# A change to a kernel

A Trainium2 kernel in raw Bass. Each change is traced through the code before it is run; then its result is given, and at the end why.

## The inputs

From the reference program:

~~~python
kernel_name = 'mk_flamingo_gated_d2_seqx_r8_b63ef2'
~~~

The reference program's inputs, by name, type and shape:

~~~text
x: float32 [8, 256, 256]
ctx_2048: float32 [8, 64, 256]
g_xattn: float32 [2]
g_ffn: float32 [2]
L0_xattn_Wq: float32 [256, 256]
L0_xattn_Wg: float32 [256, 256]
L0_xattn_bg: float32 [256]
L0_xattn_Wkv: float32 [512, 256]
L0_xattn_Wo: float32 [256, 256]
L0_ffn_router_w: float32 [8, 256]
L0_ffn_w_gate: float32 [8, 256, 176]
L0_ffn_w_up: float32 [8, 256, 176]
L0_ffn_w_down: float32 [8, 176, 256]
L0_ffn_sw_gate: float32 [256, 704]
L0_ffn_sw_up: float32 [256, 704]
L0_ffn_sw_down: float32 [704, 256]
L0_ffn_shared_gate_w: float32 [256]
L1_xattn_Wq: float32 [256, 256]
L1_xattn_bq: float32 [256]
L1_xattn_Wkv: float32 [256, 512]
L1_xattn_bkv: float32 [512]
L1_xattn_Wp: float32 [256, 256]
L1_xattn_bp: float32 [256]
L1_ffn_router_w: float32 [16, 256]
L1_ffn_gate_w: float32 [16, 176, 256]
L1_ffn_up_w: float32 [16, 176, 256]
L1_ffn_down_w: float32 [16, 256, 176]
L1_ffn_shared_gate_w: float32 [704, 256]
L1_ffn_shared_up_w: float32 [704, 256]
L1_ffn_shared_down_w: float32 [256, 704]
L1_ffn_se_gate_w: float32 [1, 256]
~~~

## The kernel

This version passes the check below. Parts that the changes do not touch are left out, as marked.

~~~python
import math
from contextlib import ExitStack
import concourse.bass as bass
from concourse import mybir
F32 = mybir.dt.float32
F16 = mybir.dt.float16
I16 = mybir.dt.int16
I32 = mybir.dt.int32
U32 = mybir.dt.uint32
ACT = mybir.ActivationFunctionType
ALU = mybir.AluOpType
AX = mybir.AxisListType.X
P = 128
D = 256
C = D // P
HEADS, HD = 16, 16
MAGIC = 1.5 * 2.0 ** 23
SW = 256.0
# ... lines 19 to 25 left out
        self.sem, self.start = sem, start
def gated_flamingo(nc, a, out):
    T = a["x"].shape[0]
    NT = T // P
    CTX = a["ctxT"].shape[1]
    NB = 8
    TB = T // NB
# ... lines 33 to 42 left out
    E = (a["gu0"].shape[0], a["gu1"].shape[0])
# ... lines 44 to 50 left out
    with ExitStack() as ctx:
        def sb(name, shape, dt=F32):
            return ctx.enter_context(nc.sbuf_tensor("sb_" + name, shape, dt))
        def sem(name):
            return ctx.enter_context(nc.semaphore(name))
        PS = ctx.enter_context(nc.psum_tensor("PS", [P, 8, 512], F32))
        x_sb = sb("x_sb", [P, NT, D])
        idf = sb("idf", [P, P])
# ... lines 59 to 71 left out
        rw = [sb(f"rw{l}", [P, 2, C, E[l] + 1], F16) for l in range(2)]
# ... lines 73 to 84 left out
        xnT = sb("xnT", [P, 2, C, T], F16)
        KV = xnT[:, :, :, :].rearrange("p h c t -> p h (c t)").rearrange(
            "p h (b m k e) -> p h b m k e", b=NB, m=C, k=2)
        xnf = sb("xnf", [P, NT, D])
# ... lines 89 to 97 left out
        nmr = sb("nmr", [P, NT])
# ... lines 99 to 101 left out
        mv = sb("mv", [P, NT, 2])
# ... lines 103 to 105 left out
        rstd = sb("rstd", [P, NT])
        wk1 = sb("wk1", [P, 4, 512])
        wkh = sb("wkh", [P, 8, 512], F16)
        w0_as_f32 = wa0[:, :, :, :].rearrange("p h c n -> p (h c n)").bitcast(F32)
        xn32 = xnT[:, :, :, :].rearrange("p h c t -> p (h c t)").bitcast(F32)
        low32 = reg32[:, 6144:half // 2].rearrange("p (r n) -> p r n", n=512)
        lg = sb("lg", [P, NT, 17])
        LO_ROW = 32
        bgh32 = lg[:, :, :].rearrange("p t e -> p (t e)")[:, 0:D // 2]
# ... lines 115 to 132 left out
        expert_k = sb("expert_k", [P, NT, 8], U32)
        past_f = sb("past_f", [1, 2, 4])
        past_i = sb("past_i", [1, 2, 4], I32)
# ... lines 136 to 141 stand in the diff
        ld_x = sem("ld_x"); ld_ctx = sem("ld_ctx"); ld_w0 = sem("ld_w0"); ld_w1 = sem("ld_w1")
        ld_small = sem("ld_small"); ld_rw = sem("ld_rw")
        hi_done = sem("hi_done"); lo_done = sem("lo_done")
# ... lines 145 to 151 left out
        stats_ready = sem("stats_ready"); rstd_ready = sem("rstd_ready")
# ... lines 153 to 164 left out
        def at_least(eng, s, base, n):
            if isinstance(base, int) and base + n <= 0:
                return
            assert isinstance(base, int) or n > 0, "a wait on a register's value has to be positive"
            if isinstance(s, Count):
                s, n = s.sem, n + s.start
            if isinstance(base, int):
                if base + n > 0:
                    eng.wait_ge(s, base + n)
            else:
                eng.wait_ge(s, base + n)
        def meet(eng, n):
            eng.drain().then_inc(phase, 1)
            eng.wait_ge(phase, 3 * n)
        brow32 = xnf[0:LO_ROW + 1, 0:3, :]
        brow_hi = xnf[0:LO_ROW + 1, 4:6, :].rearrange("p t d -> p (t d)").bitcast(F16)[:, 0:3 * D].rearrange("p (n d) -> p n d", d=D)
# ... lines 181 to 201 left out
        def stats(*tiles):
            nc.vector.drain()
            for n, t in enumerate(tiles):
                nc.vector.bn_stats(bst[:, n, :], x_sb[:, t, :])
            nc.vector.drain()
            for n, t in enumerate(tiles):
                nc.vector.bn_aggr(mv[:, t, :], bst[:, n, :])
        def stats_end(first, end):
            nc.vector.drain()
            nc.vector.tensor_scalar(ve[:, first:end], mv[:, first:end, 1], LN_EPS, None, ALU.add).then_inc(stats_ready, 1)
# ... lines 212 to 214 left out
        def mm3(out_, lhs, rhs, more=False, begun=False):
            for c in range(C):
                for n, (i, j) in enumerate(HL):
                    last = nc.tensor.matmul(out_, lhs(i, c), rhs(j, c), start=(c == 0 and n == 0 and not begun),
                                            stop=(c == C - 1 and n == 2 and not more))
            return last
        def bias_rows(out_, rows, skip=False):
            return nc.tensor.matmul(out_, ones_h[:, :], rows, start=False, stop=True, skip_group_check=skip)
        KSH = SFULL + 1
# ... lines 224 to 227 left out
        def both(name, *first):
            s = sem(name)
            return Count(s, 0), Count(s, first[0])
        r_xn = both("r_xn", NT // 2)
        r_xT = both("r_xT", NT // 2)
        r_xh = both("r_xh", NT // 2)
        r_xl = both("r_xl", NT // 2)
        r_lg = both("r_lg", NT // 2)
# ... lines 236 to 241 stand in the diff
        r_wd = both("r_wd", 1)
        r_count = both("r_count", 1)
        r_past = both("r_past", 1)
# ... lines 245 to 278 left out
        high_ld = [Count(s.sem, s.start + 32 * len(range(u, NG[1], XR))) for u, s in enumerate(e_ld[1])]
        c_used = both("c_used", NT)
        xnf_flat = xnf[:, :, :].rearrange("p t d -> p (t d)")
# ... lines 282 to 288 left out
        expert_of = [w0_as_f32[:, 1024:1024 + NS[l] * E[l]].rearrange("p (j e) -> p j e", e=E[l]) for l in range(2)]
# ... lines 290 to 300 left out
        def token_rows(ap, t, n, cols):
            r = t * P + (P if t >= NT // 2 else 0)
            return ap[r:r + n * P, cols].rearrange("(n p) d -> p n d", p=P)
# ... lines 304 to 329 stand in the diff
            nc.tensor.matmul(cnt, tri[:, :], selm[:, :, 0:E[l]], start=True, stop=False, skip_group_check=True)
            for t in range(NT):
                last = nc.tensor.matmul(PS[:, 6, (t + 1) * E[l]:(NT + 1) * E[l]], ones_h[:, :],
                                        selm[:, t:t + 1, 0:E[l]].broadcast_to([P, NT - t, E[l]]),
# ... lines 334 to 340 left out
            if k == TOPK[l] - 1:
                last.then_inc(r_list[l].sem, 1)
        def tiles_pe(pe, l):
# ... lines 344 to 386 stand in the diff
            dve.drain()
            for t in range(NT):
                nc.vector.max(best[:, t, :], lg[:, t, 0:n])
            dve.drain()
            nc.vector.tensor_tensor(ex[:, :, 0:n], lg[:, :, 0:n], bc(best[:, :, 0], n), ALU.subtract).then_inc(r_shift[l].sem, 1)
            for t in range(NT):
                nc.vector.max_index(expert_k[:, t, :], best[:, t, :], lg[:, t, 0:n])
# ... lines 394 to 403 left out
        def best_slots(dve, l):
            n, k_ = E[l], TOPK[l]
# ... lines 406 to 412 left out
        def weights_dve(dve, l):
            n = E[l]
# ... lines 415 to 488 left out
        def list_dve(dve, l):
# ... lines 490 to 497 left out
            nc.vector.tensor_tensor(expert_of[l], bc(texpf[:, 0:n], E[l]),
                                    io[:, 0:E[l]].unsqueeze(1).broadcast_to([P, n, E[l]]), ALU.is_equal)
            if l == 1:
                stores_needed(dve)
        def stores_needed(dve):
            for u in range(2):
                nc.vector.tensor_scalar(past_f[:, u, :], sm[0:1, 5, E[1] - TOPK[1]:E[1]], 0.25, -0.625 - 0.5 * u, ALU.mult, ALU.add)
# ... lines 505 to 524 left out
        def route_part_pe(pe, l, s):
            k_ = TOPK[l]
            if s == CHOICES + 1:
                counts_pe(pe, l)
            elif s == CHOICES + 3:
                tiles_pe(pe, l)
# ... lines 531 to 539 stand in the diff
                t = i * NT // 2
                sp.dma_start(token_rows(xw[l], t, NT // 2, slice(D, PK[l])), ex[:, t:t + NT // 2, 0:E[l]])\
                    .then_inc(wstored[l].sem, 16)
# ... lines 543 to 556 left out
        def out_dma(sp):
            for t in range(NT):
                at_least(sp, c_used[1], 0, t + 1)
                at_least(sp, s_accr[1], 0, t // 4 + 1)
                sp.dma_start(out.rearrange("(t p) d -> t p d", p=P)[t], x_sb[:, t, :]).then_inc(out_done, 16)
# ... lines 562 to 643 left out
        def ffn_pe(pe, l):
# ... lines 645 to 651 left out
            def shared_down(s):
# ... lines 653 to 656 left out
                first = shared_sums(l, s)
# ... lines 658 to 730 left out
        def ffn_act(act, l):
            def shared_silu(s):
# ... lines 733 to 735 left out
                nc.scalar.activation(wk1[0:r, u, :], PS[0:r, 2 * u, :], ACT.Silu, scale=1 / SW).then_inc(s_silu[l].sem, 1)
            def shared_high(s):
# ... lines 738 to 740 left out
                nc.scalar.activation(wkh[0:r, s % HR, :], wk1[0:r, 2 + u, :], ACT.Copy).then_inc(s_hh[l].sem, 1)
            for s in range(HALF + 1):
# ... lines 743 to 748 left out
                if s == 2:
                    nc.scalar.activation(numbers[l], bc(io[:, 0:P], NT), ACT.Copy).then_inc(r_numbers[l].sem, 1)
            def high_x(base, s):
                at_least(act, e_xT[l], base, s + 1)
                nc.scalar.activation(wkh[:, 2 * (s % 2), :], PS[:, 4 + s % 2, :], ACT.Copy).then_inc(e_xh[l].sem, 1)
            def group(base, s):
# ... lines 755 to 757 left out
                if inside(base, s, 0, NG[l]):
                    at_least(act, e_gu[l], base, s + 1)
                    at_least(act, e_h[l], base, s - 1)
                    nc.scalar.activation(wk1[:, u, 0:EG].rearrange("p (n i) -> p n i", n=2), PS[:, 2 * u:2 * u + 2, 0:EI],
                                         ACT.Silu, scale=1 / SW).then_inc(e_silu[l].sem, 1)
                if inside(base, s, 1, NG[l] + 1):
                    at_least(act, e_hT[l], base, s)
                    nc.scalar.activation(wkh[:, 6 - 2 * u, 0:2 * P], PS[:, 6, 0:2 * P], ACT.Copy)
                    nc.scalar.activation(wkh[0:EREM, 6 - 2 * u, 2 * P:4 * P], PS[0:EREM, 6, 2 * P:4 * P],
                                         ACT.Copy).then_inc(e_hh[l].sem, 1)
# ... lines 768 to 778 left out
        def ffn_dve(dve, l):
            n_ = E[l]
            def shared_out(b):
                at_least(dve, s_d[l], 0, (b + 1) * KSH)
                dve.drain()
                first = shared_sums(l, b * KSH)
# ... lines 785 to 826 left out
            def shared_low(s):
# ... lines 828 to 831 left out
                nc.vector.tensor_tensor(low, wk1[0:r, 2 + u, :], wkh[0:r, s % HR, :],
                                        ALU.subtract).then_inc(s_hl[l].sem, 1)
# ... lines 834 to 841 left out
            def low_x(base, s):
                at_least(dve, e_xh[l], base, s + 1)
                nc.vector.tensor_tensor(wkh[:, 2 * (s % 2) + 1, :], PS[:, 4 + s % 2, :], wkh[:, 2 * (s % 2), :],
                                        ALU.subtract).then_inc(e_xl[l].sem, 1)
# ... lines 846 to 851 left out
            def group(base, s):
# ... lines 853 to 862 left out
                if inside(base, s, 1, NG[l] + 1):
# ... lines 864 to 866 left out
                    nc.vector.tensor_tensor(wkh[LOW_AT:LOW_AT + EREM, 6 - 2 * u, 2 * P:4 * P], PS[0:EREM, 6, 2 * P:4 * P],
                                            wkh[0:EREM, 6 - 2 * u, 2 * P:4 * P], ALU.subtract).then_inc(e_hl[l].sem, 1)
# ... lines 869 to 876 left out
            for s in range(HALF, NSH + 3):
# ... lines 878 to 895 left out
                if l == 0 and i in STATS_STEPS:
                    b = STATS_STEPS.index(i)
                    stats(*range(4 * b, 4 * b + 4))
                    if b == 0:
                        stats_end(0, EARLY)
# ... lines 901 to 906 left out
        h_pT = [sem(f"h_pT{u}") for u in range(4)]; h_pv = sem("h_pv")
        o_norm = sem("o_norm"); o_T = sem("o_T"); o_hi = sem("o_hi"); o_lo = sem("o_lo"); o_y = sem("o_y"); o_x = sem("o_x")
        PAIRS = HEADS // 2
        NQ = NT * PAIRS
        AHEAD, BEHIND, LB = 2, 4, 5
        STEPS = NQ + 2 * PAIRS
# ... lines 913 to 915 left out
        GROUPS = NT // 2
        GSTEPS = 2 * PAIRS
        q_row = q_t = xn32[:, 0:2 * D]
        q_hl = xn32[:, 4 * D:6 * D].bitcast(F16).rearrange("p (h n) -> p h n", h=2)
# ... lines 920 to 927 stand in the diff
        h_any = [wk1[:, u // 2, u % 2 * (CTX // 2):(u % 2 + 1) * (CTX // 2)].bitcast(F16) for u in range(6)]
        q_iT = [w.bitcast(F16).rearrange("p (g n) -> p g n", n=P) for w in
                (*(xnf[:, 12 + 2 * u:14 + 2 * u, :].rearrange("p t d -> p (t d)") for u in range(2)), xn32[:, 10 * D:12 * D])]
        h_h = [wkh[:, 2 * u:2 * u + 2].rearrange("p a b -> p (a b)") for u in range(4)] + \
            [xnf[:, 2 * u:2 * u + 2, :].rearrange("p t d -> p (t d)").bitcast(F16) for u in range(4)]
        h_p, h_T = h_h[0::2], h_h[1::2]
        h_count = [p_.bitcast(I16) for p_ in h_p]
        k_store = xnf[:, 4:12, :].rearrange("p t d -> p (t d)").bitcast(F16)
        k_rows = [k_store[:, 8 * P * t:8 * P * (t + 1)] for t in range(KT)]
        kf = xnf[:, 12:16, :].rearrange("p t d -> p (t d)")
        def values_pe_products(pe):
            pe.wait_ge(lo_done, 5)
            for m in range(C):
                last = mm3(PS[:, 6 + m, :], lambda i, c: wkv[:, i, c, D + m * P:D + (m + 1) * P],
# ... lines 942 to 944 left out
        v_rows = [wk1[:, m, 0:CTX // 2].bitcast(F16) for m in range(C)]
        vf = [xnf[:, 8 + 2 * m:10 + 2 * m, :].rearrange("p r d -> p (r d)") for m in range(C)]
# ... lines 947 to 952 left out
        def values_act_weights(act):
            act.wait_ge(p_sv, 1)
            for c in range(C):
                last = nc.scalar.activation(wqp[:, 0, c, D:2 * D], w1v[:, c, 3 * D:4 * D], ACT.Copy,
                                            scale=svw[:, c:c + 1])
            last.then_inc(p_wh, 1)
        def values_act_copies(act):
# ... lines 960 to 962 left out
            for m in range(C):
                nc.scalar.activation(Vi[:, :, m * P:(m + 1) * P], v_bank[:, m], ACT.Copy)
        def values_dve_scales(dve):
# ... lines 966 to 974 left out
            nc.vector.tensor_scalar(svw[:, :], sv[:, :], SW * 128.0, None, ALU.mult).then_inc(p_sv, 1)
# ... lines 976 to 1000 left out
        def keys_act_rows(act, j):
            act.wait_ge(p_k, j + 1)
            nc.scalar.activation(kf[:, 2 * j * D:2 * (j + 1) * D], PS[:, 7, :], ACT.Copy).then_inc(p_kf, 1)
        def keys_dve_scales(dve, j):
# ... lines 1005 to 1013 left out
            nc.vector.tensor_scalar(r_, r_, 1.0 / SW, None, ALU.mult).then_inc(p_ks, 1)
# ... lines 1015 to 1042 left out
        def deviations_dve(dve, n, first, end):
            dve.wait_ge(rstd_ready, n)
# ... lines 1045 to 1071 left out
        def queries_act(act, G):
            at_least(act, q_xT, 0, G + 1)
            at_least(act, q_ps, 0, G)
            nc.scalar.activation(q_hl[:, 0, :], q_bank, ACT.Copy).then_inc(q_xh, 1)
        def query_copies(act, t):
            at_least(act, q_T, 0, t + 1)
            at_least(act, h_qk, 0, 2 * (t - 2) * PAIRS)
            nc.scalar.activation(q_iT[t % 3].rearrange("p g n -> p (g n)"), q_bank.bitcast(F16),
                                 ACT.Copy).then_inc(q_ready, 1)
        def queries_low(dve, G):
            at_least(dve, q_xh, 0, G + 1)
            at_least(dve, q_ps, 0, G)
            nc.vector.tensor_tensor(q_hl[:, 1, :], q_bank, q_hl[:, 0, :], ALU.subtract).then_inc(q_xl, 1)
# ... lines 1085 to 1133 left out
        def attn1_pe(pe):
# ... lines 1135 to 1142 left out
            def weighted(s):
                t, pair = s // PAIRS, s % PAIRS
                wait_transposed(pe, s)
                if pair == 0:
                    at_least(pe, o_norm, 0, t - 1)
                    if t % 2:
                        at_least(pe, o_x, 0, t // 2)
                for h in range(2):
                    head = 2 * pair + h
                    for k in range(KT):
                        last = nc.tensor.matmul(w_bank[t % 2][:, head * HD:(head + 1) * HD],
                                                h_T[s % 4][:, (h * KT + k) * P:(h * KT + k + 1) * P],
                                                Vi[:, k, head * HD:(head + 1) * HD], start=(k == 0), stop=(k == KT - 1))
                last.then_inc(h_pv, 1)
            def output_transposes(o):
                at_least(pe, o_norm, 0, 2 * o + 2)
                at_least(pe, o_x, 0, o)
                for n in range(4):
                    last = nc.tensor.transpose(o_bank[:, n * P:(n + 1) * P], o_n[o % 2][:, n * P:(n + 1) * P], idf[:, :])
                last.then_inc(o_T, 1)
            def project(o, j):
                at_least(pe, o_lo, 0, o + 1)
                out_ = o_bank[:, j * D:(j + 1) * D]
                mm3(out_, lambda i, c: o_hl[:, i, (2 * j + c) * P:(2 * j + c + 1) * P],
                    lambda i, c: wqp[:, i, c, D:2 * D], more=True)
                last = bias_rows(out_, brow[:, BP, :])
                if j == 1:
                    last.then_inc(o_y, 1)
            at_least(pe, s_h[0], 0, NSH)
            pe.wait_ge(p_kpad, 1)
# ... lines 1173 to 1182 stand in the diff
                G = query_step(s, TO_PE)
                if G is not None:
                    queries_pe(pe, G)
# ... lines 1186 to 1193 left out
                if o is not None:
                    output_transposes(o)
                for j in range(2):
# ... lines 1197 to 1203 stand in the diff
                wait_transposed(act, s - 4)
                if s == 2:
                    at_least(act, c_used[0], 0, NT)
                for h in range(2):
                    head = 2 * pair + h
                    at_least(act, h_max, 0, 2 * s + h + 1)
                    nc.scalar.activation(h_count[s % 4][:, h * CTX:(h + 1) * CTX], PS[:, (2 * s + h) % LB, :], ACT.Exp, scale=-1.0, bias=h_nb[u][:, h:h + 1],
                                         accum_out=o_sum[v][:, head:head + 1]).then_inc(h_exp, 1)
            def output_high(o):
                at_least(act, o_T, 0, o + 1)
                at_least(act, o_y, 0, o)
# ... lines 1215 to 1224 stand in the diff
                if G is not None:
                    queries_act(act, G)
                for j in range(2):
                    G = query_step(s, COPIES + 2 * j)
                    if G is not None:
                        query_copies(act, 2 * G + j)
# ... lines 1231 to 1237 stand in the diff
                for h in range(2):
                    at_least(dve, h_qk, 0, 2 * s + h + 1)
                    nc.vector.tensor_scalar(h_any[(2 * s + h) % 6], PS[:, (2 * s + h) % LB, :], LEVELS, None, ALU.add, ALU.min,
                                            accum_out=h_nb[s % 3][:, h:h + 1]).then_inc(h_max, 1)
            def normalised(t):
                at_least(dve, h_pv, 0, (t + 1) * PAIRS)
                at_least(dve, o_T, 0, t // 2 - 1)
                nc.vector.reciprocal(small[:, 4], o_sum[t % 2])
                dve.drain()
                nc.vector.tensor_tensor(o_n[t // 2 % 2][:, t % 2 * D:(t % 2 + 1) * D].rearrange("p (h d) -> p h d", d=HD),
                                        w_bank[t % 2].rearrange("p (h d) -> p h d", d=HD), bc(small[:, 4], HD),
                                        ALU.mult).then_inc(o_norm, 1)
            def output_low(o):
                at_least(dve, o_hi, 0, o + 1)
                at_least(dve, o_y, 0, o)
                nc.vector.scalar_tensor_tensor(o_hl[:, 1, :], o_bank, FRAC, o_hl[:, 0, :],
                                               ALU.mult, ALU.subtract).then_inc(o_lo, 1)
            def update(o):
# ... lines 1256 to 1265 stand in the diff
                if s == 2:
                    stats(*range(NT - LATE, NT))
                    stats_end(EARLY, NT)
                if s == 5:
                    deviations_dve(dve, 4, EARLY, NT)
                if pair == BEHIND + 1 and 1 <= t <= NT:
                    normalised(t - 1)
# ... lines 1273 to 1285 left out
                if o is not None:
                    output_low(o)
                o = output_step(s, 11)
                if o is not None:
                    update(o)
# ... lines 1291 to 1298 stand in the diff
        items += gu1[:GU_EARLY]
        items += [(P, a["dn1"][e].rearrange("(c p) n -> p c n", c=2), DN[1][:, e, 0], DN[1][:, e, 1]) for e in range(E[1])]
        items += gu1[GU_EARLY:]
# ... lines 1302 to 1311 left out
        ROUNDS0 = 2 + E[0] // 2
# ... lines 1313 to 1324 left out
        def split_part(pl, n, part):
            rows, src, hi, lo = items[n]
            w = staged(n)
            if part == 0:
# ... lines 1329 to 1333 left out
                nc.gpsimd.tensor_scalar(hi, w, SW / 16, 16.0, ALU.mult, ALU.mult)
            elif part == 1:
                nc.gpsimd.tensor_scalar(w, w, SW / 16, 16.0, ALU.mult, ALU.mult)
            else:
                pl.drain()
                nc.gpsimd.tensor_tensor(lo, w, hi, ALU.subtract).then_inc(stg_split[n % 4], 1)
# ... lines 1340 to 1366 left out
        def _(sp):
# ... lines 1368 to 1371 left out
            sp.dma_start(x_sb[:, :, :], a["x"].rearrange("(t p) d -> p t d", p=P)).then_inc(ld_x, 16)
# ... lines 1373 to 1380 left out
            for l in range(2):
                sp.dma_start(rwf[l].rearrange("p (c n) -> p c n", c=C),
                             a[f"rw{l}"].rearrange("(c p) n -> p c n", c=C)).then_inc(ld_rw, 16)
# ... lines 1384 to 1424 left out
        def split_on_pool(pl, slot, seen, cols, hi, lo, rows=P):
# ... lines 1426 to 1430 left out
            return nc.gpsimd.tensor_tensor(lo, w, hi, ALU.subtract).then_inc(stg_split[slot], 1)
# ... lines 1432 to 1488 left out
        def query_integers(pl, t):
# ... lines 1490 to 1493 left out
            nc.gpsimd.tensor_scalar(qt, qt, 0.25 / SW, MAGIC, ALU.mult, ALU.add)
# ... lines 1495 to 1498 left out
        def query_parts(pl, t):
# ... lines 1500 to 1506 left out
            nc.gpsimd.tensor_tensor(q_i[:, u, :, 1, :], q3, q_i[:, u, :, 0, :], ALU.subtract).then_inc(q_int, 1)
        def ahead_pool(pl, inverse_deviation):
# ... lines 1509 to 1514 left out
            inverse_deviation(2, 0, EARLY)
# ... lines 1516 to 1525 left out
                gather_rows(pl, t)
            split_items(pl, LATER_ITEMS + 1, BEFORE_KEYS)
        def attn1_pool(pl, inverse_deviation):
# ... lines 1529 to 1534 stand in the diff
                G = query_step(s, ROWS)
                if G is not None:
                    if 2 * G == EARLY:
# ... lines 1538 to 1547 left out
        def _(pl):
            nc.gpsimd.memset(zero[:, :], 0.0).then_inc(const_ready, 1)
            nc.gpsimd.memset(mhalf[:, :], -0.5)
            nc.gpsimd.memset(idf[:, :], 0.0)
# ... lines 1552 to 1555 left out
            whole = xnf[:, NT - 1, :].bitcast(I32)
# ... lines 1557 to 1562 left out
            nc.gpsimd.affine_select(out=idf[:, :], in_=idf[:, :], compare_op=ALU.not_equal, fill=1.0, base=0,
# ... lines 1564 to 1579 left out
            nc.gpsimd.tensor_copy(idh[:, :], idf[:, :])
# ... lines 1581 to 1584 left out
            nc.gpsimd.tensor_scalar(bg[:, :], bg[:, :], SW, 0.0, ALU.mult, ALU.add)
            nc.gpsimd.tensor_scalar(brow32, brow32, SW, 0.0, ALU.mult, ALU.add)
# ... lines 1587 to 1593 left out
            nc.gpsimd.tensor_tensor(bgh[lo], bg[lo], bg_hi[lo], ALU.subtract)
            nc.gpsimd.tensor_tensor(brow[lo], brow32[lo], brow_hi[lo], ALU.subtract)
            pl.drain().then_inc(rows_ready, 1)
            def inverse_deviation(n, first=0, end=NT):
                pl.wait_ge(stats_ready, n + 1)
                nc.gpsimd.tensor_tensor(rstd[:, first:end], ve[:, first:end], mhalf[:, first:end],
                                        ALU.pow).then_inc(rstd_ready, 1)
            inverse_deviation(0)
            split_layer0(pl)
            inverse_deviation(1)
            split_experts0(pl, E[0] - 2, E[0])
# ... lines 1605 to 1611 stand in the diff
        def _(act):
            act.wait_ge(ld_ctx, 16)
            nc.scalar.activation(ctxT[:, 0].rearrange("p c n -> p (c n)"), ctxf, ACT.Copy).then_inc(hi_done, 1)
            act.wait_ge(ld_w0, 16)
            for cols in W0_PARTS:
                nc.scalar.activation(wa0[:, 0, :, cols], w0v[:, :, cols], ACT.Copy, scale=SW).then_inc(hi_done, 1)
            def high_w1():
                act.wait_ge(ld_w1, 16)
                nc.scalar.activation(wqp[:, 0, :, 0:D], w1v[:, :, 0:D], ACT.Copy, scale=SW)
                nc.scalar.activation(wkv[:, 0, :, :], w1v[:, :, D:3 * D], ACT.Copy, scale=SW).then_inc(hi_done, 1)
                act.wait_ge(ld_rw, 32)
                for l in range(2):
                    nc.scalar.activation(rw[l][:, 0].rearrange("p c n -> p (c n)"), rwf[l], ACT.Copy, scale=SW).then_inc(hi_done, 1)
                act.wait_ge(ld_small, 112)
                nc.scalar.activation(tg[:, :], g4[:, :], ACT.Tanh).then_inc(tg_ready, 1)
            for t in range(KT + 1):
                u = t % 2
                if t < KT:
# ... lines 1630 to 1632 left out
                    nc.scalar.activation(wk1[:, 2 * u, 0:D], PS[:, u, 0:D], ACT.Exp, scale=1 / SW)
                    nc.scalar.activation(wk1[:, 2 * u, D:2 * D], PS[:, u, 0:D], ACT.Relu, scale=1 / SW)
                    nc.scalar.activation(wkh[:, 2 * u, 0:D], PS[:, u, D:2 * D], ACT.Copy, scale=1 / SW).then_inc(kv_parts, 1)
                    act.wait_ge(kv_k, t + 1)
                    nc.scalar.activation(wkh[:, 2 * u + 1, 0:D], wk1[:, 2 * u + 1, 0:D], ACT.Copy).then_inc(kv_kh, 1)
                if t == 0:
                    high_w1()
                for b in (2 * t - 2, 2 * t - 1) if t >= 1 else ():
                    act.wait_ge(sum_f, b + 1)
                    nc.scalar.activation(KV[:, 0, b].rearrange("p m k e -> p (m k e)"), la_t[b % 2],
                                         ACT.Copy).then_inc(sum_hi, 1)
            meet(act, 1)
            act.wait_ge(nm_ready, 1)
            def normalise(base, s):
                at_least(act, a_xT, base, s - 1)
                for i in range(2):
                    if isinstance(base, int):
                        t = 2 * (base + s) + i
                        xt, r, m = x_sb[:, t, :], rstd[:, t:t + 1], nmr[:, t:t + 1]
                    else:
                        t = bass.ds(base * 2 + (2 * s + i), 1)
                        xt, r, m = x_sb[:, t, :].rearrange("p o d -> p (o d)"), rstd[:, t], nmr[:, t]
                    last = nc.scalar.activation(xnf[:, 2 * (s % 2) + i, :], xt, ACT.Identity, bias=m, scale=r)
                last.then_inc(a_xn, 1)
            def high_x(base, s):
                at_least(act, a_xT, base, s + 1)
                nc.scalar.activation(la_x[s % 2][0], PS[:, 0, :], ACT.Copy).then_inc(a_xh, 1)
            def batch(s):
                if s < NB - 1:
                    high_x(0, s + 1)
                if s < NB - 2:
                    normalise(0, s + 2)
                if 3 <= s < NB + 3:
                    at_least(act, a_ogT, 0, s - 2)
                    at_least(act, a_out, 0, s - 3)
                    nc.scalar.activation(la_oh, PS[:, 5, :], ACT.Copy).then_inc(a_ogh, 1)
                if s < NB:
                    at_least(act, a_qg, 0, s + 1)
                    at_least(act, a_phi, 0, s)
                    nc.scalar.activation(la_e, PS[:, 1, :], ACT.Exp, scale=1 / SW)
                    nc.scalar.activation(la_r, PS[:, 1, :], ACT.Relu, scale=1 / SW)
                    at_least(act, a_og, 0, s - 1)
                    nc.scalar.activation(la_t[s % 2], PS[:, 2, :], ACT.Tanh, scale=0.5 / SW).then_inc(a_act, 1)
                    at_least(act, a_phi, 0, s + 1)
                    at_least(act, a_nd, 0, s)
                    nc.scalar.activation(la_ph, la_phi, ACT.Copy).then_inc(a_phih, 1)
# ... lines 1679 to 1686 left out
            normalise(0, 0)
            normalise(0, 1)
            high_x(0, 0)
            for s in range(NB + 3):
                batch(s)
            meet(act, 2)
# ... lines 1693 to 1699 stand in the diff
            dve.wait_ge(hi_done, 1)
            nc.vector.tensor_tensor(ctxT[:, 1].rearrange("p c n -> p (c n)"), ctxf,
                                    ctxT[:, 0].rearrange("p c n -> p (c n)"), ALU.subtract).then_inc(lo_done, 1)
            for n, cols in enumerate(W0_PARTS):
                dve.wait_ge(hi_done, n + 2)
                nc.vector.scalar_tensor_tensor(wa0[:, 1, :, cols], w0v[:, :, cols], SW, wa0[:, 0, :, cols],
                                               ALU.mult, ALU.subtract).then_inc(lo_done, 1)
            def low_w1():
                dve.wait_ge(hi_done, 5)
                nc.vector.scalar_tensor_tensor(wqp[:, 1, :, 0:D], w1v[:, :, 0:D], SW, wqp[:, 0, :, 0:D],
                                               ALU.mult, ALU.subtract)
                nc.vector.scalar_tensor_tensor(wkv[:, 1, :, :], w1v[:, :, D:3 * D], SW, wkv[:, 0, :, :],
                                               ALU.mult, ALU.subtract).then_inc(lo_done, 1)
                dve.wait_ge(hi_done, 7)
                for l in range(2):
                    nc.vector.scalar_tensor_tensor(rw[l][:, 1].rearrange("p c n -> p (c n)"), rwf[l], SW,
                                                   rw[l][:, 0].rearrange("p c n -> p (c n)"), ALU.mult, ALU.subtract)
                dve.wait_ge(tg_ready, 1)
                nc.vector.tensor_scalar(tgw[:, :], tg[:, :], 1 / SW, None, ALU.mult)
# ... lines 1719 to 1722 left out
            def keys_halves(t):
                u = t % 2
                dve.wait_ge(kv_parts, t + 1)
                nc.vector.scalar_tensor_tensor(wk1[:, 2 * u + 1, 0:D], wk1[:, 2 * u, 0:D], 1.0, wk1[:, 2 * u, D:2 * D],
                                               ALU.min, ALU.add).then_inc(kv_k, 1)
                nc.vector.scalar_tensor_tensor(wkh[:, 2 * u, D:2 * D], PS[:, u, D:2 * D], 1 / SW, wkh[:, 2 * u, 0:D],
                                               ALU.mult, ALU.subtract)
                dve.wait_ge(kv_kh, t + 1)
                nc.vector.tensor_tensor(wkh[:, 2 * u + 1, D:2 * D], wk1[:, 2 * u + 1, 0:D], wkh[:, 2 * u + 1, 0:D],
                                        ALU.subtract).then_inc(kv_kl, 1)
# ... lines 1733 to 1757 left out
            dve.wait_ge(rstd_ready, 1)
            nc.vector.scalar_tensor_tensor(nmr[:, :], mv[:, :, 0], -1.0, rstd[:, :], ALU.mult, ALU.mult)\
                .then_inc(nm_ready, 1)
            def low_x(base, s):
                at_least(dve, a_xh, base, s + 1)
                nc.vector.tensor_tensor(la_x[s % 2][1], PS[:, 0, :], la_x[s % 2][0], ALU.subtract).then_inc(a_xl, 1)
            def batch(s):
# ... lines 1765 to 1770 left out
                if 3 <= s < NB + 3:
                    at_least(dve, a_ogh, 0, s - 2)
                    nc.vector.tensor_tensor(la_ol, PS[:, 5, :], la_oh, ALU.subtract).then_inc(a_ogl, 1)
                if s >= 4:
                    at_least(dve, a_out, 0, s - 3)
                    t = 2 * (s - 4)
                    xt = x_sb[:, t:t + 2, :].rearrange("p t d -> p (t d)")
                    nc.vector.scalar_tensor_tensor(xt, PS[:, 6, :], tg[:, 0:1], xt, ALU.mult, ALU.add).then_inc(a_x, 1)
                    stats(t, t + 1)
# ... lines 1780 to 1788 left out
                if 1 <= s < NB + 1:
                    at_least(dve, a_nd, 0, s)
                    z = la_z.rearrange("p i h -> p (i h)")
                    nc.vector.tensor_scalar(z, PS[:, 4, 0:2 * HEADS], Z_EPS, None, ALU.add)
# ... lines 1793 to 1801 left out
                if s < NB:
                    at_least(dve, a_phih, 0, s + 1)
                    at_least(dve, a_nd, 0, s)
                    nc.vector.tensor_tensor(la_pl, la_phi, la_ph, ALU.subtract).then_inc(a_phil, 1)
            low_x(0, 0)
            for s in range(NB + 4):
                batch(s)
            stats_end(0, NT)
            meet(dve, 2)
# ... lines 1811 to 1817 stand in the diff
            pe.wait_ge(lo_done, 2)
            pe.wait_ge(const_ready, 2)
            def keys_values(t):
                last = mm3(PS[:, t % 2, :], lambda i, c: ctxT[:, i, c, t * P:(t + 1) * P],
# ... lines 1822 to 1824 left out
            for t in range(KT):
# ... lines 1826 to 1835 left out
                for b in (2 * t, 2 * t + 1):
                    r = slice(SB_ * (b % 2), SB_ * (b % 2 + 1))
                    for m in range(C):
# ... lines 1839 to 1841 left out
                        for n, (i, j) in enumerate(HL):
# ... lines 1843 to 1846 left out
            meet(pe, 1)
            pe.wait_ge(rows_ready, 1)
            def tokens(base, s):
                at_least(pe, a_xn, base, s + 1)
                at_least(pe, a_xl, base, s)
                for i in range(2):
                    for c in range(C):
                        last = nc.tensor.transpose(PS[:, 0, c * TB + i * P:c * TB + (i + 1) * P],
                                                   xnf[:, 2 * (s % 2) + i, c * P:(c + 1) * P], idf[:, :])
# ... lines 1856 to 1862 left out
            def batch(s):
# ... lines 1864 to 1877 left out
                if 1 <= s < NB + 1:
                    at_least(pe, a_phil, 0, s)
                    at_least(pe, a_og, 0, s - 1)
                    for k in range(2):
                        for i in range(2):
                            for m in range(C):
                                n_ = P // HD if k else P
                                o_ = PS[:, 3 + k, (i * C + m) * n_:(i * C + m + 1) * n_]
                                for n, (h, j) in enumerate(HL):
                                    last = nc.tensor.matmul(o_, (la_ph, la_pl)[h][:, m * TB + i * P:m * TB + (i + 1) * P],
# ... lines 1888 to 1891 left out
                if 2 <= s < NB + 2:
                    at_least(pe, a_og, 0, s - 1)
                    at_least(pe, a_ogl, 0, s - 2)
                    for i in range(2):
                        for c in range(C):
                            last = nc.tensor.transpose(PS[:, 5, c * TB + i * P:c * TB + (i + 1) * P],
                                                       la_og[:, i * D + c * P:i * D + (c + 1) * P], idf[:, :])
                    last.then_inc(a_ogT, 1)
                if s >= 3:
                    at_least(pe, a_ogl, 0, s - 2)
                    at_least(pe, a_x, 0, s - 3)
                    for i in range(2):
                        last = mm3(PS[:, 6, i * D:(i + 1) * D],
                                   lambda h, c: (la_oh, la_ol)[h][:, c * TB + i * P:c * TB + (i + 1) * P],
# ... lines 1906 to 1912 left out
            for s in range(NB + 3):
                batch(s)
            meet(pe, 2)
# ... lines 1916 to 1922 stand in the diff
def laid_out(inputs):
    import numpy as np
    v = {k: np.asarray(a) for k, a in inputs.items()}
# ... lines 1926 to 1940 left out
    for l, (g, u, d) in enumerate(((v["L0_ffn_sw_gate"], v["L0_ffn_sw_up"], v["L0_ffn_sw_down"]),
# ... lines 1942 to 1964 left out
~~~

## The check

Each version is built for the chip and then run in the instruction-level simulator with its race detector on. The run must end, and the outputs must be finite and agree with the reference within bounds. A version can fail by a data race, a semaphore race, a deadlock, NaN or inf, wrong values, a read of memory that it has not written, or a refusal by the build. The simulator fills memory that was never written with NaN and refuses most reads of bytes that still belong to an earlier tile.

## Change 1, to the kernel above

~~~diff
--- before.py
+++ after.py
@@ -136,6 +136,7 @@
         past_seen = sb("past_seen", [1, 2, 4])
         texp = sb("texp", [1, max(NS)], I32)
         tile_e = sb("tile_e", [P, P], F16)
+        o_hl = sb("o_hl", [P, 2, 2 * D], F16)
         texpf = sb("texpf", [P, max(NS)])
         phase = sem("phase")
         const_ready = sem("const_ready")
@@ -236,6 +237,11 @@
         r_lgc = both("r_lgc", NT // 2)
         r_xd = both("r_xd", NT // 2)
         r_nm = both("r_nm", 1)
+        PAIR_ORDER = (tuple(range(NT // 2)), (4, 5, 6, 0, 1, 2, 3, 7))
+        NM_ENDS = ((NT,), (NT - 4, NT - 2, NT))
+        NM_STEP = HEADS * (NT // 2 - 1) - 1
+        def scale_of(l, j):
+            return next(i + 1 for i, end in enumerate(NM_ENDS[l]) if 2 * j < end)
         r_shift = both("r_shift", 1)
         r_exp = both("r_exp", 1)
         r_sel = both("r_sel", 1)
@@ -304,26 +310,31 @@
         CHOICES = 1
         LIST_STEP = tuple(CHOICES + k + 4 for k in TOPK)
         FIRST_STEPS = tuple(max(HALF + 2, n + 1) for n in LIST_STEP)
+        def route_turn(pe, l, k):
+            j = PAIR_ORDER[l][k]
+            at_least(pe, r_xn[l], 0, k + 1)
+            at_least(pe, r_xd[l], 0, k + 1)
+            at_least(pe, r_xl[l], 0, k - 1)
+            for c in range(C):
+                for i in range(2):
+                    last = nc.tensor.transpose(PS[:, k % 2, c * TB + i * P:c * TB + (i + 1) * P],
+                                               xnf[:, 2 * j + i, c * P:(c + 1) * P], idf[:, :])
+            last.then_inc(r_xT[l].sem, 1)
+        def route_logits(pe, l, k):
+            n = E[l] + 1
+            at_least(pe, r_xl[l], 0, k + 1)
+            at_least(pe, r_lgc[l], 0, k - 1)
+            for i in range(2):
+                t = 2 * PAIR_ORDER[l][k] + i
+                last = mm3(PS[:, 2 + k % 2, i * n:(i + 1) * n], lambda i, c: xnT[:, i, c, t * P:(t + 1) * P],
+                           lambda j, c: rw[l][:, j, c, :])
+            last.then_inc(r_lg[l].sem, 1)
         def route_pe(pe, l):
-            n = E[l] + 1
-            for j in range(NT // 2 + 1):
-                if j < NT // 2:
-                    at_least(pe, r_xn[l], 0, j + 1)
-                    at_least(pe, r_xd[l], 0, j + 1)
-                    at_least(pe, r_xl[l], 0, j - 1)
-                    for c in range(C):
-                        for i in range(2):
-                            last = nc.tensor.transpose(PS[:, j % 2, c * TB + i * P:c * TB + (i + 1) * P],
-                                                       xnf[:, 2 * j + i, c * P:(c + 1) * P], idf[:, :])
-                    last.then_inc(r_xT[l].sem, 1)
-                if j >= 1:
-                    at_least(pe, r_xl[l], 0, j)
-                    at_least(pe, r_lgc[l], 0, j - 2)
-                    for i in range(2):
-                        t = 2 * (j - 1) + i
-                        last = mm3(PS[:, 2 + (j - 1) % 2, i * n:(i + 1) * n], lambda i, c: xnT[:, i, c, t * P:(t + 1) * P],
-                                   lambda j, c: rw[l][:, j, c, :])
-                    last.then_inc(r_lg[l].sem, 1)
+            for k in range(NT // 2 + 1):
+                if k < NT // 2:
+                    route_turn(pe, l, k)
+                if k >= 1:
+                    route_logits(pe, l, k - 1)
         def counts_pe(pe, l):
             at_least(pe, r_sel[l], 0, 1)
             cnt = PS[:, 6, 0:(NT + 1) * E[l]]
@@ -344,43 +355,57 @@
             at_least(pe, r_past[l], 0, 1)
             nc.tensor.matmul(PS[:, 6, 288:288 + NS[l]], tile_e[:, :], idh[:, 0:NS[l]], start=True, stop=True,
                              skip_group_check=True).then_inc(r_texp[l].sem, 1)
+        def route_even(act, l, k):
+            t = 2 * PAIR_ORDER[l][k]
+            at_least(act, r_nm[l], 0, scale_of(l, t // 2))
+            nc.scalar.activation(xnf[:, t, :], x_sb[:, t, :], ACT.Identity, bias=nmr[:, t:t + 1],
+                                 scale=rstd[:, t:t + 1]).then_inc(r_xn[l].sem, 1)
+        def route_high(act, l, k):
+            j = PAIR_ORDER[l][k]
+            at_least(act, r_xT[l], 0, k + 1)
+            nc.scalar.activation(xnT[:, 0, :, j * TB:(j + 1) * TB],
+                                 PS[:, k % 2, :].rearrange("p (c n) -> p c n", c=C), ACT.Copy).then_inc(r_xh[l].sem, 1)
         def route_act(act, l):
-            act.wait_ge(rstd_ready, 2 + 3 * l)
-            at_least(act, r_nm[l], 0, 1)
-            for j in range(NT // 2 + 1):
-                if j < NT // 2:
-                    t = 2 * j
-                    nc.scalar.activation(xnf[:, t, :], x_sb[:, t, :], ACT.Identity, bias=nmr[:, t:t + 1],
-                                         scale=rstd[:, t:t + 1]).then_inc(r_xn[l].sem, 1)
-                if j >= 1:
-                    at_least(act, r_xT[l], 0, j)
-                    nc.scalar.activation(xnT[:, 0, :, (j - 1) * TB:j * TB],
-                                         PS[:, (j - 1) % 2, :].rearrange("p (c n) -> p c n", c=C), ACT.Copy).then_inc(r_xh[l].sem, 1)
+            act.wait_ge(rstd_ready, 2)
+            for k in range(NT // 2 + 1):
+                if k < NT // 2:
+                    route_even(act, l, k)
+                if k >= 1:
+                    route_high(act, l, k - 1)
         def softmax_act(act, l):
             at_least(act, r_shift[l], 0, 1)
             nc.scalar.activation(ex[:, :, 0:E[l]], ex[:, :, 0:E[l]], ACT.Exp)
             nc.scalar.activation(sm[:, 1, :], lg[:, :, E[l]], ACT.Exp, scale=-1.0).then_inc(r_exp[l].sem, 1)
+        def route_scale(dve, l, ready, first, end):
+            dve.wait_ge(rstd_ready, ready)
+            nc.vector.scalar_tensor_tensor(nmr[:, first:end], mv[:, first:end, 0], -1.0, rstd[:, first:end], ALU.mult, ALU.mult)\
+                .then_inc(r_nm[l].sem, 1)
+        def route_odd(dve, l, k):
+            t = 2 * PAIR_ORDER[l][k] + 1
+            nc.vector.tensor_scalar(xnf[:, t, :], x_sb[:, t, :], mv[:, t, 0:1], rstd[:, t:t + 1],
+                                    ALU.subtract, ALU.mult).then_inc(r_xd[l].sem, 1)
+        def route_low(dve, l, k):
+            j = PAIR_ORDER[l][k]
+            at_least(dve, r_xh[l], 0, k + 1)
+            nc.vector.tensor_tensor(xnT[:, 1, :, j * TB:(j + 1) * TB], PS[:, k % 2, :].rearrange("p (c n) -> p c n", c=C),
+                                    xnT[:, 0, :, j * TB:(j + 1) * TB], ALU.subtract).then_inc(r_xl[l].sem, 1)
+        def route_scores(dve, l, k):
+            n = E[l]
+            t = 2 * PAIR_ORDER[l][k]
+            at_least(dve, r_lg[l], 0, k + 1)
+            nc.vector.tensor_scalar(lg[:, t:t + 2, 0:n + 1],
+                                    PS[:, 2 + k % 2, 0:2 * (n + 1)].rearrange("p (i e) -> p i e", i=2),
+                                    1 / SW, None, ALU.mult).then_inc(r_lgc[l].sem, 1)
         def route_dve(dve, l):
-            n = E[l]
-            dve.wait_ge(rstd_ready, 2 + 3 * l)
-            nc.vector.scalar_tensor_tensor(nmr[:, :], mv[:, :, 0], -1.0, rstd[:, :], ALU.mult, ALU.mult)\
-                .then_inc(r_nm[l].sem, 1)
-            def normalise(t):
-                nc.vector.tensor_scalar(xnf[:, t, :], x_sb[:, t, :], mv[:, t, 0:1], rstd[:, t:t + 1],
-                                        ALU.subtract, ALU.mult).then_inc(r_xd[l].sem, 1)
-            normalise(1)
-            for j in range(NT // 2 + 1):
-                if j + 1 < NT // 2:
-                    normalise(2 * j + 3)
-                if j < NT // 2:
-                    at_least(dve, r_xh[l], 0, j + 1)
-                    nc.vector.tensor_tensor(xnT[:, 1, :, j * TB:(j + 1) * TB], PS[:, j % 2, :].rearrange("p (c n) -> p c n", c=C),
-                                            xnT[:, 0, :, j * TB:(j + 1) * TB], ALU.subtract).then_inc(r_xl[l].sem, 1)
-                if j >= 1:
-                    at_least(dve, r_lg[l], 0, j)
-                    nc.vector.tensor_scalar(lg[:, 2 * j - 2:2 * j, 0:n + 1],
-                                            PS[:, 2 + (j - 1) % 2, 0:2 * (n + 1)].rearrange("p (i e) -> p i e", i=2),
-                                            1 / SW, None, ALU.mult).then_inc(r_lgc[l].sem, 1)
+            route_scale(dve, l, 2, 0, NT)
+            route_odd(dve, l, 0)
+            for k in range(NT // 2 + 1):
+                if k + 1 < NT // 2:
+                    route_odd(dve, l, k + 1)
+                if k < NT // 2:
+                    route_low(dve, l, k)
+                if k >= 1:
+                    route_scores(dve, l, k - 1)
         def best_dve(dve, l):
             n, k_ = E[l], TOPK[l]
             hot = w0_as_f32[:, 0:k_ * NT * n // 2].bitcast(F16).rearrange("p (k t e) -> p k t e", k=k_, e=n)
@@ -531,9 +556,9 @@
             elif CHOICES + 4 <= s < CHOICES + 4 + k_:
                 list_pe(pe, l, s - CHOICES - 4)
         def table_dma(sp, l):
-            for j in range(NT // 2):
-                at_least(sp, r_xn[l], 0, j + 1)
-                at_least(sp, r_xd[l], 0, j + 1)
+            for k, j in enumerate(PAIR_ORDER[l]):
+                at_least(sp, r_xn[l], 0, k + 1)
+                at_least(sp, r_xd[l], 0, k + 1)
                 sp.dma_start(token_rows(xw[l], 2 * j, 2, slice(0, D)), xnf[:, 2 * j:2 * j + 2, :]).then_inc(stored[l].sem, 16)
             at_least(sp, r_wd[l], 0, 1)
             for i in range(2):
@@ -920,8 +945,7 @@
         small = slotv
         q_ic = xn32[:, 8 * D:16 * D].bitcast(F16).rearrange("p (t n) -> p t n", t=2)[:, :, 0:4 * D]
         q_i = q_ic.rearrange("p t (h i d) -> p t h i d", i=4, d=HD)
-        o_n = [xn32[:, u * D:(u + 2) * D] for u in (2, 14)]
-        o_hl = xn32[:, 6 * D:8 * D].bitcast(F16).rearrange("p (h n) -> p h n", h=2)
+        o_n = [xn32[:, 2 * D:4 * D], wk1[:, 3, :]]
         q_s = small[:, 2:4, :]
         o_sum = [small[:, 6 + u] for u in range(2)]
         h_nb = [small[:, 10 + u, 0:2] for u in range(3)]
@@ -1173,10 +1197,10 @@
             for s in range(AHEAD):
                 logits(s)
             at_least(pe, s_accr[0], 0, BLK)
-            for s in range(STEPS):
+            for s in range(NQ):
                 if s + AHEAD < NQ:
                     logits(s + AHEAD)
-                if BEHIND <= s < NQ + BEHIND:
+                if s >= BEHIND:
                     weighted(s - BEHIND)
                 if s == 0:
                     query_transposes(pe, 1)
@@ -1197,7 +1221,23 @@
                     o = output_step(s, 8 + j)
                     if o is not None:
                         project(o, j)
-            meet(pe, 3)
+            for k in range(BEHIND):
+                weighted(NQ - BEHIND + k)
+                if k < 3:
+                    route_turn(pe, 1, k)
+                if 1 <= k:
+                    route_logits(pe, 1, k - 1)
+            last_ = GROUPS - 1
+            output_transposes(last_)
+            route_turn(pe, 1, 3)
+            route_turn(pe, 1, 4)
+            project(last_, 0)
+            project(last_, 1)
+            route_logits(pe, 1, 3)
+            for k in range(5, NT // 2):
+                route_turn(pe, 1, k)
+                route_logits(pe, 1, k - 1)
+            route_logits(pe, 1, NT // 2 - 1)
         def attn1_act(act):
             def exponentials(s):
                 u, pair, v = s % 3, s % PAIRS, (s // PAIRS) % 2
@@ -1215,10 +1255,9 @@
                 nc.scalar.activation(o_hl[:, 0, :], o_bank, ACT.Copy, scale=FRAC).then_inc(o_hi, 1)
             at_least(act, s_hl[0], 0, NSH)
             at_least(act, s_d[0], 0, NSH)
-            for s in range(STEPS):
+            for s in range(NQ):
                 t, pair = s // PAIRS, s % PAIRS
-                if s < NQ:
-                    exponentials(s)
+                exponentials(s)
                 if s == 1:
                     query_copies(act, 1)
                 G = query_step(s, HIGH_Q)
@@ -1231,7 +1270,21 @@
                 o = output_step(s, 6)
                 if o is not None:
                     output_high(o)
-            meet(act, 3)
+            route_even(act, 1, 0)
+            route_even(act, 1, 1)
+            route_high(act, 1, 0)
+            route_even(act, 1, 2)
+            route_high(act, 1, 1)
+            at_least(act, h_pv, 0, NQ)
+            route_even(act, 1, 3)
+            route_high(act, 1, 2)
+            route_even(act, 1, 4)
+            output_high(GROUPS - 1)
+            for k in range(5, NT // 2):
+                route_high(act, 1, k - 2)
+                route_even(act, 1, k)
+            for k in range(NT // 2 - 2, NT // 2):
+                route_high(act, 1, k)
         def attn1_dve(dve, combine):
             def maxima(s):
                 at_least(dve, h_exp, 0, 2 * (s - 3) + 2)
@@ -1256,10 +1309,9 @@
                 at_least(dve, o_y, 0, o + 1)
                 xt = x_sb[:, 2 * o:2 * o + 2, :].rearrange("p t d -> p (t d)")
                 nc.vector.scalar_tensor_tensor(xt, o_bank, tgw[:, 1:2], xt, ALU.mult, ALU.add).then_inc(o_x, 1)
-            for s in range(STEPS):
+            for s in range(NQ):
                 t, pair = s // PAIRS, s % PAIRS
-                if s < NQ:
-                    maxima(s)
+                maxima(s)
                 if s < 2:
                     for n in range(LATE // 2):
                         combine(NT - LATE + s * LATE // 2 + n)
@@ -1291,8 +1343,42 @@
                 o = output_step(s, 15)
                 if o is not None:
                     stats(2 * o, 2 * o + 1)
-            stats_end(0, NT)
-            meet(dve, 3)
+                if s == NM_STEP:
+                    stats_end(0, NM_ENDS[1][0])
+                if s == NM_STEP + 7:
+                    route_scale(dve, 1, 5, 0, NM_ENDS[1][0])
+            stats_end(NM_ENDS[1][0], NM_ENDS[1][1])
+            route_odd(dve, 1, 0)
+            route_odd(dve, 1, 1)
+            route_scale(dve, 1, 6, NM_ENDS[1][0], NM_ENDS[1][1])
+            route_low(dve, 1, 0)
+            route_odd(dve, 1, 2)
+            route_low(dve, 1, 1)
+            route_scores(dve, 1, 0)
+            normalised(NT - 1)
+            route_odd(dve, 1, 3)
+            route_low(dve, 1, 2)
+            route_scores(dve, 1, 1)
+            route_odd(dve, 1, 4)
+            output_low(GROUPS - 1)
+            route_low(dve, 1, 3)
+            route_odd(dve, 1, 5)
+            route_scores(dve, 1, 2)
+            route_low(dve, 1, 4)
+            route_odd(dve, 1, 6)
+            update(GROUPS - 1)
+            stats(NT - 2, NT - 1)
+            stats_end(NM_ENDS[1][1], NT)
+            route_scores(dve, 1, 3)
+            route_low(dve, 1, 5)
+            route_scores(dve, 1, 4)
+            route_low(dve, 1, 6)
+            route_scores(dve, 1, 5)
+            route_scale(dve, 1, 7, NM_ENDS[1][1], NT)
+            route_odd(dve, 1, 7)
+            route_scores(dve, 1, 6)
+            route_low(dve, 1, 7)
+            route_scores(dve, 1, 7)
         items = []
         gu1 = [(P, a["gu1"][e].rearrange("(c p) n -> p c n", c=C), GU[1][:, e, 0], GU[1][:, e, 1]) for e in range(E[1])]
         GU_EARLY = half // (4 * EG)
@@ -1529,6 +1615,8 @@
             for s in range(NQ):
                 if s == 3:
                     inverse_deviation(3, EARLY, NT)
+                if s == NM_STEP + 2:
+                    inverse_deviation(4, 0, NM_ENDS[1][0])
                 n, part = split_turn(s)
                 if n is not None:
                     split_part(pl, n, part)
@@ -1605,7 +1693,8 @@
             ffn_pool(pl, 0)
             ahead_pool(pl, inverse_deviation)
             attn1_pool(pl, inverse_deviation)
-            inverse_deviation(4)
+            inverse_deviation(5, NM_ENDS[1][0], NM_ENDS[1][1])
+            inverse_deviation(6, NM_ENDS[1][1], NT)
             ffn_pool(pl, 1)
             combine_rows(pl)
         @block.scalar
@@ -1693,7 +1782,6 @@
             route_act(act, 0)
             ffn_act(act, 0)
             attn1_act(act)
-            route_act(act, 1)
             ffn_act(act, 1)
         @block.vector
         def _(dve):
@@ -1811,7 +1899,6 @@
             route_dve(dve, 0)
             combine = ffn_dve(dve, 0)
             attn1_dve(dve, combine)
-            route_dve(dve, 1)
             ffn_dve(dve, 1)
         @block.tensor
         def _(pe):
@@ -1916,7 +2003,6 @@
             route_pe(pe, 0)
             ffn_pe(pe, 0)
             attn1_pe(pe)
-            route_pe(pe, 1)
             ffn_pe(pe, 1)
 _INS = ["x", "ctxT", "wa0", "wa1", "rw0", "rw1", "gu0", "gu1", "dn0", "dn1", "sgu0", "sgu1", "sdn0", "sdn1",
         "g_xattn", "g_ffn", "bq", "bk", "bp", "bvT", "bg"]
~~~

### Trace

1. The diff, hunk by hunk.
 - `o_hl` becomes its own tensor [P, 2, 512] F16, 2048 bytes per partition.
 - `PAIR_ORDER`, `NM_ENDS`, `NM_STEP` and `scale_of` are added.
 - Route code for PE, ACT and DVE is split into per-turn functions: PS banks 0/1 for transposes, 2/3 for logits; semaphores `r_xn`, `r_xd`, `r_xT`, `r_xh`, `r_xl`, `r_lg`, `r_lgc`, `r_nm`.
 - `table_dma` follows `PAIR_ORDER`.
 - `o_n[1]` moves to `wk1[:, 3, :]`.
 - The attention loops stop at NQ, `meet(…, 3)` goes, and hand-written tails interleave layer 1's routing with the last output group.
 - Statistics are ended in three parts, with three Pool `inverse_deviation` calls (4, 5, 6).
 - The three `route_*(…, 1)` calls go.

2. Sizes. The transposes put two 128-token tiles in `TB`, so TB = 256, T = 2048, NT = 16. PAIRS = 8, NQ = 128, GROUPS = 8. `PAIR_ORDER[1]` has 8 entries, matching NT // 2. `NM_ENDS[1]` = (12, 14, 16), NM_STEP = 16·7 − 1 = 111.

3. Do layer 0's rewritten functions alter its handshake? With k in place of j: a turn waits for `r_xl` ≥ k − 1, logits wait for `r_xl` ≥ k + 1 and `r_lgc` ≥ k − 1. The old logits at j = k + 1 waited for j and j − 2, the same numbers. DVE issues odd 0, then odd k + 1, low k, scores k − 1, as before. Layer 0 is unchanged.

4. Can the first layer-1 turn overwrite a live logits bank? Logits use bank (2s + h) % 5; s = 127 uses banks 4 and 0. `route_turn(pe, 1, 0)` writes bank 0 after `r_xn` ≥ 1 and `r_xd` ≥ 1. ACT increments `r_xn` in `route_even` behind `exponentials(127)`, DVE increments `r_xd` behind `maxima(127)`. Both queues are strict FIFO by the Trainium skill's TensorE page, and the increments ride on engine instructions. Banks 1, 2 and 3 were last used at entries 251, 252 and 253. Closed.

5. Are `xnf` tiles still live? Probability buffers for s % 4 = 2, 3 occupy tiles 0 to 7. Turns 0, 1, 2 take pairs 4, 5, 6 (tiles 8 to 13). Tiles 12:14 hold `q_iT[0]` for t = 15, read by the logits of s ≤ 127, which the final exponentials and maxima await through `h_qk`/`h_max`. Pair 0 waits on ACT for `h_pv` ≥ 128, and on DVE through `normalised(15)`, also 128. These overlays are ordered.

6. Is `xnT` still live? Pair j takes D/2 floats at j·D/2 in each 4D block. Pair 4 takes 2D:2.5D, 6D:6.5D, 10D:10.5D, 14D:14.5D. `o_n[0]` was last read for group 6, whose `o_T` was consumed by ACT; `q_iT[2]` was last read for tile 14. Group 7 now uses `wk1` row 3, and `h_any` covers rows 0 to 2 only. `staged` is left out, so a hidden user of row 3 cannot be checked. The new `o_hl` is written in both halves (ACT half 0, DVE half 1) before `project`.

7. Do the statistics counts match? `stats_ready` reaches 4 before this part; `stats_end` for [0:12], [12:14] and [14:16] makes 5, 6, 7. `inverse_deviation(4/5/6)` waits for those and raises `rstd_ready` to 5, 6, 7, which `route_scale` awaits. Relative to the layer's start, `r_nm` becomes 1, 2, 3 as the three `route_scale` calls complete. The numbers agree; their place in the queues remains to be walked.

8. Tail, first part. ACT: even 0, even 1, high 0, even 2, high 1, then `h_pv` ≥ 128. `scale_of` gives 1, 1, 2 for pairs 4, 5, 6. DVE: odd 0, odd 1, scale 2, low 0, odd 2, low 1, scores 0, `normalised(15)`. PE turn 2 needs `r_xn` 3, `r_xd` 3, `r_xl` 1; all arrive. Logits 1 need `r_xl` 2, supplied before `normalised(15)`. `weighted(127)` follows, `h_pv` reaches 128, and all three move on.

9. Middle part. ACT: even 3, high 2, even 4, `output_high(7)` on `o_T` ≥ 8. DVE: odd 3, low 2, scores 1, odd 4, `output_low(7)`. PE: output transposes, turns 3 and 4, projections. PE turn 4 has `r_xn` 5, `r_xd` 5, `r_xl` 3. Then DVE: low 3, odd 5, scores 2, low 4, odd 6, `update(7)`, statistics, `stats_end(14, 16)`, scores 3, low 5, scores 4. PE turn 5 needs `r_xn` 6, `r_xd` 6, `r_xl` 4, and turn 6 needs 7, 7, 5; both are met.

10. Does the last turn close as well? ACT's loop `for k in range(5, NT // 2)` runs `route_high(act, 1, k - 2)` then `route_even(act, 1, k)`:
 - k = 5: high 3, even 5.
 - k = 6: high 4, even 6.
 - k = 7: high 5, even 7.
 The following loop does high 6 and high 7.
 Even 7 is pair 7, t = 14. `scale_of(1, 7)` tests 14 < 12, 14 < 14, 14 < 16 and gives 3. So even 7 waits for relative `r_nm` ≥ 3.

11. Who supplies the third `r_nm`? DVE's `route_scale(dve, 1, 7, NM_ENDS[1][1], NT)`, which stands after `route_low(dve, 1, 6)` and `route_scores(dve, 1, 5)`. `route_low(dve, 1, 6)` waits for `r_xh` ≥ 7. The seventh `r_xh` increment of the layer is high 6, behind even 7 on ACT. After high 5 only six exist. ACT holds at even 7 with `r_nm` 2 of 3; DVE holds at low 6 with `r_xh` 6 of 7.

12. Could another increment break this ring? Layer 0 gives `r_nm` exactly one, already taken by the start offset of 1; the absolute value is 3 and the wait asks 4. `r_xh` has start 8 and value 14, and the wait asks 15. Only `route_scale` and `route_high` raise them. PE can finish turn 6 but increments neither. Pool's `inverse_deviation(6)` raises `rstd_ready`, which neither stuck wait names.

13. The ring is certain on every schedule: ACT even 7 → DVE third scale → DVE low 6 → ACT high 6 → ACT even 7. Space growth and hidden lines that may use `phase` or `wk1` row 3 remain unresolved but show no earlier fault. The forecast is a deadlock near the end of layer 1's routing.

Verdict before the run: it deadlocks (chance of passing: 3 in 100).

### Result

The version deadlocked.

~~~text
DeadlockException: Deadlock detected!
simulate(): machine quiescent with 23 timeline(s) still parked — deadlock:
  core 0 I-12365: parked on SemWait { wait: SyncWait { sync_type: semaphore, id: 156, ant_name: Some("r_xn"), wait_mode: sem_ge_imm, wait_value: Some(16), wait_reg: None }, receive_overhead_ns: 12 }
  core 0 I-1724: parked on SemWait { wait: SyncWait { sync_type: semaphore, id: 175, ant_name: Some("r_ids"), wait_mode: sem_ge_imm, wait_value: Some(2), wait_reg: None }, receive_overhead_ns: 8 }
  core 0 I-3552: parked on SemWait { wait: SyncWait { sync_type: semaphore, id: 163, ant_name: Some("r_nm"), wait_mode: sem_ge_imm, wait_value: Some(4), wait_reg: None }, receive_overhead_ns: 8 }
  core 0 I-5839: parked on SemWait { wait: SyncWait { sync_type: semaphore, id: 158, ant_name: Some("r_xh"), wait_mode: sem_ge_imm, wait_value: Some(15), wait_reg: None }, receive_overhead_ns: 7 }
[cut]
~~~

## Trying a fix

Steps 10 to 13 found it: `r_nm` waiting for 4 is ACT's even 7, `r_xh` waiting for 15 is DVE's low 6. `r_xn` 16 asks for that missing even 7; `r_ids` 2 is likely downstream. The rest is cut. The third scale must precede low 6.

~~~diff
--- before.py
+++ after.py
@@ -1373,7 +1373,7 @@
             route_low(dve, 1, 5)
             route_scores(dve, 1, 4)
+            route_scale(dve, 1, 7, NM_ENDS[1][1], NT)
             route_low(dve, 1, 6)
             route_scores(dve, 1, 5)
-            route_scale(dve, 1, 7, NM_ENDS[1][1], NT)
             route_odd(dve, 1, 7)
             route_scores(dve, 1, 6)
~~~

The third scale now needs only `rstd_ready` 7, fed by Pool after `stats_end(14, 16)`, which already stands earlier. Even 7 then runs, high 6 follows, and low 6, odd 7 and the last turn close. No count or space changes. The remaining risk is a left-out line of the feed-forward part that relies on the old pair order or on a removed `meet`, which the deadlock hid. Chance of passing: 83 in 100.

The patched version passed the check.

The pass confirms that the one moved line opens the ring; it was not run on a chip. It cures the fault and keeps every part of the change. `route_scores(dve, 1, 5)` waits behind Pool's last power, but this adds no order: it stands behind `route_low(dve, 1, 6)` in both versions. `route_low(dve, 1, 6)` needs that power in any case, through the third scale, even 7 and high 6 as ACT queues them. "The third scale must precede low 6" is too strong: by the printed waits, high 6 ahead of even 7 on ACT would also open it. "`r_ids` 2 is likely downstream" guessed at left-out lines.

## Why change 1 failed

The deciding rule comes from the code's waits and the strict FIFO that the skill pages give for ScalarE and VectorE: an increment queued behind a stuck wait cannot arrive. By that rule a chip would hang as well (not run). In the passing kernel, one `r_nm` increment came before all turns, so no later turn could hold it back.

The trace in hindsight. The forecast was right. Steps 10 and 11 decided it by placing even 7 before high 6 on ACT and the third scale after low 6 on DVE, and step 12 ruled out any other supplier.

Step 6 left a hidden user of `wk1` row 3 open, and step 13 left space and `phase` open. The build reached simulation, so space did not refuse the kernel. The patched version keeps the row move and the removed `meet(…, 3)` and passes, so under the simulator both are settled, but not for a chip. The trace named no second fault, and none showed.

To carry over. When a wait at the head of a routine is split into staged waits inside hand-interleaved queues, find for each stage the increment that meets it and list everything queued before it. Check that none of those instructions needs, directly or through other queues, something queued behind the waiting one.
